# A change to a kernel

A Trainium2 kernel in raw Bass for eight cores. Each change is traced through the code before it is run; then its result is given, and at the end why.

## The inputs

From the reference program:

~~~python
kernel_name = 'mk_xattn_ffn_d1_seqx_r4_cef4a8'
~~~

The reference program's inputs, by name, type and shape, before any split over the cores:

~~~text
x: float32 [16, 256, 512]
ctx_2048: float32 [16, 256, 512]
L0_xattn_Wq: float32 [256, 256]
L0_xattn_bq: float32 [256]
L0_xattn_Wk: float32 [256, 256]
L0_xattn_bk: float32 [256]
L0_xattn_Wv: float32 [256, 256]
L0_xattn_bv: float32 [256]
L0_xattn_Wo: float32 [256, 256]
L0_xattn_bo: float32 [256]
L0_ffn_A: float32 [8, 64, 512]
L0_ffn_B: float32 [8, 512, 64]
L0_ffn_Wr: float32 [8, 512]
L0_ffn_br: float32 [8]
~~~

## The kernel

This version passes the check below. Parts that the changes do not touch are left out, as marked.

~~~python
from contextlib import ExitStack
import concourse.bass as bass
from concourse import mybir
F32 = mybir.dt.float32
F32R = mybir.dt.float32r
ALU = mybir.AluOpType
ACT = mybir.ActivationFunctionType
X_AXIS = mybir.AxisListType.X
P = 128
CORES = 8
ALL_BATCHES, C, T = 16, 256, 512
BATCHES = ALL_BATCHES // CORES
HEADS, KC = 16, 16
SCALE = float(KC) ** -0.5
E, R, D = 8, 64, 512
EPS = 1e-5
CH = C // P
DCH = D // P
QUADS = HEADS // 4
PIECES = T // P
STEPS = QUADS * PIECES
LAG = 6
UNITS = 4 * STEPS
S1_BANKS = 3
# ... lines 25 to 31 stand in the diff
SPARE = 3
NORM = 14
QUAD_NORM = [0, 3, 7, 10]
ROUTE = 10
BLOCKS = T // 32
V_ROW = 3 * (KC + 1) + 32
BANK_TURNS = {
    "side": [("q1", 0), ("k1", 1), ("v0", 1), ("v1", 1), ("out0", 0), ("out1", 0), ("x_turn0", 0), ("x_turn1", 0),
# ... lines 40 to 49 stand in the diff
PE_AT = {
# ... lines 51 to 70 stand in the diff
}
def s1_slot(unit):
    return unit + max(0, (unit - 2) // TURN_EVERY)
# ... lines 74 to 77 left out
def s2_places():
    places, free, last = [], [], {}
    for unit in range(BATCHES * UNITS):
        bank = unit % S2_BANKS if unit < LAST_UNITS else (unit - LAST_UNITS) % (S2_BANKS + 1)
        places.append(bank)
        free.append(last.get(bank))
        last[bank] = unit
    return places, free
S2_PLACE, S2_FREE = s2_places()
def stand_alone(eng, sem):
    eng.sem_inc(sem, 1)
def xattn_experts(nc, x, ctx_in, wq_t, wk_t, wv_t, wo_t, bq, bk, bv, bo, a_t, b_t, wr_t, br, out):
    with ExitStack() as stack:
        def sb(name, shape, dt=F32):
            return stack.enter_context(nc.sbuf_tensor(name, shape, dt))
        def bank(name):
            return stack.enter_context(nc.psum_tensor(name, [P, 512], F32))
        def sem(name):
            return stack.enter_context(nc.semaphore(name))
# ... lines 97 to 103 left out
        wo = sb("wo", [P, CH, C])
        bq_sb = sb("bq_sb", [P, CH])
        bk_sb = sb("bk_sb", [P, CH])
        bv_sb = sb("bv_sb", [P, C])
        bo_sb = sb("bo_sb", [P, CH])
        a_parts = split("a", [P, DCH, E * R])
# ... lines 110 to 116 stand in the diff
        ctx = [sb(f"ctx{b}", [P, CH, T]) for b in range(BATCHES)]
        xn = [sb(f"xn{b}", [P, CH, T]) for b in range(BATCHES)]
        q_hi = sb("q_hi", [P, CH, T], F32R)
        q_lo = sb("q_lo", [P, CH, T], F32R)
        k_hi = sb("k_hi", [P, CH, T], F32R)
# ... lines 122 to 134 left out
        x2 = [part[:, :, :].bitcast(F32) for part in (q_hi, k_hi)]
        xn2 = hidden = sb("row_tiles", [P, CH, T])
        y_out = sb("y_out", [P, CH, T])
        xn2_t_parts = hidden_t_parts = split("turned_rows", [P, CH, DCH, P])
# ... lines 139 to 142 left out
        minus_mean1 = sb("minus_mean1", [P, CH])
        shift1 = sb("shift1", [P, CH])
        stats2 = sb("stats2", [P, CH, 6])
# ... lines 146 to 152 stand in the diff
        exp_logit = sb("exp_logit", [P, CH, E])
        exp_sum = sb("exp_sum", [P, CH, 1])
        weight = sb("weight", [P, CH, 1])
        is_top = sb("is_top", [P, CH, E])
        top_rank = sb("top_rank", [P, CH, E])
        best_rank = sb("best_rank", [P, CH, 1])
        chosen = sb("chosen", [P, CH, E])
        gate = sb("gate", [P, CH, E])
        s1_bank = [bank(f"s1_bank{i}") for i in range(S1_BANKS)]
        s2_bank = [bank(f"s2_bank{i}") for i in range(S2_BANKS)]
# ... lines 163 to 169 stand in the diff
        for n in range(BATCHES * QUADS - 1):
            bank_of[f"max{n}", 0] = s1_bank[turn_slot(n) % S1_BANKS]
        first_weights_in = [sem(f"{name}_in") for name in ("wk", "wq", "wv")]
# ... lines 173 to 181 left out
        passed = sem("passed")
        x_in = [[sem(f"x{b}_in{c}") for c in range(CH)] for b in range(BATCHES)]
        ctx_in_sem = [sem(f"ctx{b}_in") for b in range(BATCHES)]
        x_again_in = [sem(f"x{b}_again_in") for b in range(BATCHES)]
# ... lines 186 to 191 left out
        out_stored = [sem(f"out_stored{t}") for t in range(CH)]
        s1_ready = sem("s1_ready")
        max_done = sem("max_done")
        s2_ready = sem("s2_ready")
        exp_done = sem("exp_done")
        pv_done = sem("pv_done")
        norm_done = sem("norm_done")
# ... lines 199 to 208 left out
        out_ready = sem("out_ready")
        x2_done = sem("x2_done")
        x_turned = sem("x_turned")
# ... lines 212 to 219 stand in the diff
        hidden_t_hi_done = sem("hidden_t_hi_done")
        hidden_t_lo_done = sem("hidden_t_lo_done")
        y_ready = sem("y_ready")
        y_done = sem("y_done")
# ... lines 224 to 227 left out
        stats2_done = sem("stats2_done")
# ... lines 229 to 231 left out
        route_done = sem("route_done")
        exp_logit_done = sem("exp_logit_done")
        def quad_v(q):
            return v_ones[:, q, :, 0:4 * (KC + 1)].rearrange("p s (i k) -> p s i k", k=KC + 1)
        x_view = x.rearrange("b (c p) t -> b p c t", p=P)
# ... lines 237 to 243 stand in the diff
        @block.sync
        def _(sp):
            def load_x(b):
                for c in range(CH):
                    sp.dma_start(xn[b][:, c, :], x_view[b, :, c, :]).then_inc(x_in[b][c], 16)
            def load_ctx(b):
                sp.dma_start(ctx[b][:, :, :], ctx_view[b, :, :, :]).then_inc(ctx_in_sem[b], 16)
            def stack_chunk(b, c):
                if b == 0:
                    sp.wait_ge(k_stack_set[c], 1)
                    sp.wait_ge(q_stack_set[c], 1)
                else:
                    sp.wait_ge(k_stack_set[CH], 2)
                    sp.wait_ge(q_stack_set[CH], 2)
                for name, to, parts, rows in ((f"k{c}", k_stack, (k_hi, k_hi, k_lo), (0, 2, 1)),
                                              (f"q{c}", q_stack, (q_hi, q_hi, q_lo), (0, 1, 2))):
                    sp.wait_ge(qk_hi_done, projected(name, b))
                    for n, part in zip(rows, parts):
                        if part in (k_lo, q_lo):
                            sp.wait_ge(qk_lo_done, projected(name, b))
                        sp.dma_start(to[b][n:P:4, 4 * c:4 * c + 4, :].bitcast(F32),
                                     part[:, c, :].bitcast(F32)).then_inc(stack_in[c], 16)
            def stack_max(n):
                b, q = n // QUADS, n % QUADS
                for m, done in enumerate((max_hi_done, max_lo_done)):
                    sp.wait_ge(done, n + 1)
                    to = q_stack[b][SPARE + 32 * m:P:HALF, 2 * q:2 * q + 2, :]
                    sp.dma_start(to.bitcast(F32), max_rows[:, m, :].bitcast(F32)).then_inc(max_rows_in[q], 16)
            def store(b, t):
# ... lines 273 to 278 stand in the diff
            load_x(0)
            load_ctx(0)
            sp.dma_start(wk_raw[:, :, :], wk_t).then_inc(first_weights_in[0], 16)
            sp.dma_start(wq_raw[:, :, :], wq_t).then_inc(first_weights_in[1], 16)
            load_bias(bk_sb, bk, bk_in)
            load_bias(bq_sb, bq, bq_in)
            sp.dma_start(wv[:, :, :], wv_t).then_inc(first_weights_in[2], 16)
            load_x(1)
            sp.dma_start(bv_sb[:, :], bv.partition_broadcast(P)).then_inc(bv_in, 16)
            def load_later_weights():
                for to, src in later_loads:
                    sp.dma_start(to, src).then_inc(later_weights_in, 16)
                sp.wait_ge(qk_ready, projected("q1", 0))
                sp.wait_ge(v_ready, 2)
                for half in range(2):
                    sp.dma_start(a_raw[half][:, :, :], a_t[:, 2 * half:2 * half + 2, :]).then_inc(a_in, 16)
            def load_b():
                sp.wait_ge(qk_ready, projected("q1", 1))
                sp.wait_ge(v_ready, 4)
                for half in range(2):
                    sp.dma_start(b_raw[half][:, :, :], b_t[:, 2 * half:2 * half + 2, :]).then_inc(b_in, 16)
            def load_x_again(b):
                for c in range(CH):
                    sp.wait_ge(stack_in[c], 2 * 96)
                sp.dma_start(x2[b], x_view[b, :, :, :]).then_inc(x_again_in[b], 16)
# ... lines 304 to 311 left out
            for b in range(BATCHES):
                load_x_again(b)
            stack_max(2)
# ... lines 315 to 325 stand in the diff
            nc.gpsimd.memset(v_ones[:, :, :, :], 0.0).then_inc(ident_set, 1)
            for e in range(E):
                last = nc.gpsimd.memset(rank[:, :, e:e + 1], float(E - e))
            last.then_inc(ident_set, 1)
# ... lines 330 to 333 left out
            for q in range(QUADS):
                last = nc.gpsimd.memset(quad_v(q)[:, :, :, KC:KC + 1], 1.0)
            last.then_inc(ident_set, 1)
            pool.wait_ge(ident_set, 6)
            def bias_v(b, q):
# ... lines 339 to 344 left out
                bias = bv_sb[:, 64 * q:64 * q + 64].rearrange("p (i k) -> p i k", k=KC)
# ... lines 346 to 360 left out
            def layernorm2(batch, c):
                pool.wait_ge(rstd2_done, batch * 2 + (c + 1))
                nc.gpsimd.tensor_scalar(xn2[:, c, :], x2[batch][:, c, :], mean_var2[:, c, 0:1], rstd2[:, c:c + 1],
                                        ALU.subtract, ALU.mult).then_inc(xn2_done, 1)
# ... lines 365 to 419 left out
        def _(act):
# ... lines 421 to 427 left out
            def high_part(batch, name):
                n, chunk = projected(name, batch), int(name[1])
                hi, bias = {"k": (k_hi, bk_sb), "q": (q_hi, bq_sb)}[name[0]]
# ... lines 431 to 433 left out
                nc.scalar.activation(hi[:, chunk, :], bank_of[name, batch][:, :], ACT.Identity,
                                     bias=bias[:, chunk:chunk + 1]).then_inc(qk_hi_done, 1)
                if batch:
                    nc.scalar.activation(second_qk[n - 5], bank_of[name, batch][:, :], ACT.Identity,
                                         bias=bias[:, chunk:chunk + 1]).then_inc(qk_raw_done, 1)
            def v_out(batch, half):
                act.wait_ge(v_ready, batch * 2 + (half + 1))
                if batch * 4 > 0:
                    act.wait_ge(v_ones_done, batch * 4)
                nc.scalar.copy(v_plain[:, 2 * half:2 * half + 2, :].rearrange("p s c -> p (s c)"),
                               bank_of[f"v{half}", batch][:, :]).then_inc(v_plain_done, 1)
            def max_high(n):
                act.wait_ge(max_turned, n + 1)
                if n:
                    act.wait_ge(max_rows_in[(n - 1) % QUADS], 32 * ((n - 1) // QUADS + 1))
# ... lines 449 to 461 stand in the diff
                act.wait_ge(shift1_done, 2)
                nc.scalar.activation(xn[1][:, c, :], xn[1][:, c, :], ACT.Identity, bias=shift1[:, c:c + 1],
                                     scale=rstd1[:, c:c + 1]).then_inc(xn_done, 1)
            def pair_heads(to, raw, kc):
                nc.scalar.copy(to[:, kc, :].rearrange("p (c a m) -> p c a m", c=CH, a=2),
                               raw[:, kc, :].rearrange("p (c m a) -> p c a m", c=CH, a=2)).then_inc(weights_paired, 1)
            def fill_rows(to, value, done):
                wide = to.shape[1] * T
                act.wait_ge(ident_set, 4)
                nc.scalar.activation(to.rearrange("p h t -> p (h t)"), minus_half[:, 0:1].to_broadcast([P, wide]),
                                     ACT.Copy, bias=value, scale=0.0).then_inc(done, 1)
            def split_router():
                act.wait_ge(later_weights_in, 16 * len(later_loads))
                nc.scalar.copy(wr_parts[0][:, :, :], wr_raw[:, :, :]).then_inc(weights_hi_done, 1)
# ... lines 476 to 490 stand in the diff
                    if at == ACT_AT["value_first"]:
                        v_out(0, 1)
                        fill_rows(q_stack[1][:, 4:8, :], 0.0, q_stack_set[CH])
                    for name in PROJECTIONS[1]:
                        if at == ACT_AT[name]:
# ... lines 496 to 502 left out
                    if at in ACT_AT["value_second"]:
                        v_out(1, ACT_AT["value_second"].index(at))
                    if at in ACT_AT["split_b"]:
                        split_half(b_parts, b_raw, ACT_AT["split_b"].index(at), b_in)
                    if at in ACT_AT["x_turn"]:
# ... lines 508 to 517 stand in the diff
                        exps((g - LAG) // STEPS, (g - LAG) % STEPS, i)
            fill_rows(q_stack[0][:, 0:4, :], 0.0, q_stack_set[0])
            for n, (to, raw) in enumerate(((wk, wk_raw), (wq, wq_raw))):
# ... lines 521 to 531 left out
            fill_rows(q_stack[1][:, 0:4, :], 0.0, q_stack_set[CH])
            for g in range(STEPS_ALL + LAG + 1):
# ... lines 534 to 542 stand in the diff
            def set_keys(c):
                nc.vector.memset(k_stack[0][:, 4 * c:4 * c + 4, :].bitcast(F32), 1.0).then_inc(k_stack_set[c], 1)
            def row_max(batch, q, piece, i):
                unit = batch * UNITS + 16 * q + 4 * piece + i
                dve.wait_ge(s1_ready, unit + 1)
                nc.vector.tensor_reduce(neg_max[:, q, i % 2, PIECES * (i // 2) + piece:PIECES * (i // 2) + piece + 1],
                                        s1_bank[s1_slot(unit) % S1_BANKS][:, :], X_AXIS, ALU.max,
                                        negate=True).then_inc(max_done, 1)
# ... lines 551 to 554 left out
            def low_part(name):
                chunk = int(name[1])
                hi, lo, bias = {"k": (k_hi, k_lo, bk_sb), "q": (q_hi, q_lo, bq_sb)}[name[0]]
# ... lines 558 to 584 left out
            def turned_low(batch, parts, name, t, need_sem, need, done):
                dve.wait_ge(need_sem, need)
                hi, lo = (part[:, t, :, :].rearrange("p d r -> p (d r)") for part in parts)
                nc.vector.tensor_tensor(lo, bank_of[f"{name}{t}", batch][:, :], hi, ALU.subtract).then_inc(done, 1)
            def statistics(c, source, stats, done):
                nc.vector.bn_stats(stats[:, c, :], source[:, c, :]).then_inc(done, 1)
            def mean_variance(batch, c, stats, mean_var, done, need):
                dve.wait_ge(done, batch * 4 + need)
                stand_alone(dve, passed)
                nc.vector.bn_aggr(mean_var[:, c, :], stats[:, c, :]).then_inc(done, 1)
# ... lines 595 to 603 left out
            def residual(batch, c):
                dve.wait_ge(out_ready, batch * 2 + (c + 1))
                dve.wait_ge(later_weights_in, 16 * len(later_loads))
                dve.wait_ge(x_again_in[batch], 16)
                nc.vector.scalar_tensor_tensor(
                    out=x2[batch][:, c, :], in0=bank_of[f"out{c}", batch][:, :], scalar=bo_sb[:, c:c + 1],
                    in1=x2[batch][:, c, :], op0=ALU.add, op1=ALU.add).then_inc(x2_done, 1)
            def statistics2(batch, c):
                dve.wait_ge(x2_done, batch * 2 + (c + 1))
                statistics(c, x2[batch], stats2, stats2_done)
# ... lines 614 to 659 stand in the diff
                    bank_of[f"hidden{t}", batch][:, :].rearrange("p (e r) -> p e r", e=E),
                    gate[:, t, :].unsqueeze(2).to_broadcast([P, E, R]), ALU.mult).then_inc(hidden_done, 1)
            def result(batch, t):
                dve.wait_ge(y_ready, batch * 2 + (t + 1))
                if batch > 0:
# ... lines 665 to 670 stand in the diff
                    if g < STEPS_ALL:
                        row_max(g // STEPS, g % STEPS // PIECES, g % PIECES, i)
                    if g % QUADS == 0 and 0 < g <= STEPS_ALL and i == 2:
                        max_low(g // QUADS - 1)
                    if at in DVE_AT["normalise"]:
# ... lines 676 to 682 left out
                    if at in DVE_AT["statistics2"]:
                        statistics2(0, DVE_AT["statistics2"].index(at))
                    if at in DVE_AT["aggregate2"]:
                        c = DVE_AT["aggregate2"].index(at)
                        mean_variance(0, c, stats2, mean_var2, stats2_done, 2 * c + 1)
# ... lines 688 to 706 stand in the diff
            def finish():
# ... lines 708 to 731 stand in the diff
            for c in range(CH):
                mean_variance(0, c, stats1, mean_var1, stats1_done, 2 + c)
# ... lines 734 to 748 left out
        def _(pe):
# ... lines 750 to 753 left out
            def wait_for_slot(slot):
                last = slot - S1_BANKS
# ... lines 756 to 770 left out
            def scores_less_max(batch, s, i):
# ... lines 772 to 776 left out
                unit = batch * UNITS + 4 * s + i
# ... lines 778 to 784 left out
            def probs_times_v(batch, s):
                q, piece = s // PIECES, s % PIECES
                if piece == 0:
                    pe.wait_ge(v_ones_done, batch * 4 + (q + 1))
                    last = QUAD_NORM[q - 1] if q else QUAD_NORM[QUADS - 1] - NORM
                    if batch * NORM + (last + 1) > 0:
                        pe.wait_ge(norm_done, batch * NORM + (last + 1))
                pe.wait_ge(exp_done, batch * UNITS + (4 * s + 4))
                for i in range(4):
                    last = nc.tensor.matmul(pv_bank[32 * i:32 * i + 32, :], v_ones[:, q, piece, (KC + 1) * i:(KC + 1) * i + 32],
                                            probs[:, s % 2, i, :], start=piece == 0, stop=piece == PIECES - 1)
                last.then_inc(pv_done, 1)
            bank_free = {
                ("v0", 0): (qk_lo_done, 1), ("v1", 0): (qk_lo_done, 2), ("k0", 1): (qk_lo_done, 3),
                ("k1", 1): (qk_lo_done, 4), ("q0", 1): (v_plain_done, 1), ("q1", 1): (v_plain_done, 2),
# ... lines 800 to 812 stand in the diff
            }
            def wait_for_bank(name, batch):
                if (name, batch) in bank_free:
                    pe.wait_ge(*bank_free[name, batch])
            def products(chunks):
                return [(part, other, chunk) for part, other in ((0, 0), (0, 1), (1, 0)) for chunk in range(chunks)]
            def project(name, batch, weights, source, c, kc):
                last = nc.tensor.matmul(bank_of[name, batch][:, :], weights[:, kc, P * c:P * c + P],
# ... lines 821 to 829 stand in the diff
                    pe.wait_ge(ctx_in_sem[batch], 16)
                if batch == 0:
# ... lines 832 to 840 left out
            def value(batch, half, n):
                if n == 0:
                    wait_for_bank(f"v{half}", batch)
# ... lines 844 to 846 left out
                for kc in range(CH):
                    last = nc.tensor.matmul(bank_of[f"v{half}", batch][:, C * n:C * n + C], ctx[batch][:, kc, rows],
# ... lines 849 to 851 left out
            def output(batch, c, kc):
# ... lines 853 to 856 left out
                last = nc.tensor.matmul(bank_of[f"out{c}", batch][:, :], wo[:, kc, P * c:P * c + P],
                                        heads[kc][:, :], start=kc == 0, stop=kc == 1)
                if kc == 1:
                    last.then_inc(out_ready, 1)
            def turn_max(n):
# ... lines 862 to 865 left out
                pe.wait_ge(max_done, TURN_EVERY * (n + 1))
                nc.tensor.matmul(bank_of[f"max{n}", 0][0:4 * PIECES, 0:P],
                                 neg_max[:, n % QUADS, :, :].rearrange("p a k -> p (a k)"),
                                 ident[:, :], start=True, stop=True).then_inc(max_turned, 1)
            def turn_x(batch, t):
                wait_for_bank(f"x_turn{t}", batch)
                pe.wait_ge(xn2_done, batch * 2 + (t + 1))
                for d in range(DCH):
# ... lines 874 to 896 stand in the diff
                    pe.wait_ge(weights_lo_done, 3)
                    pe.wait_ge(xn2_t_hi_done, batch * 2 + (t + 1))
                for n in range(3 * unit, 3 * unit + 3):
                    if n == 2 * DCH:
                        pe.wait_ge(xn2_t_lo_done, batch * 2 + (t + 1))
                    part, a_part, d = products(DCH)[n]
                    last = nc.tensor.matmul(bank_of[f"hidden{t}", batch][:, :], xn2_t_parts[part][:, t, d, :],
                                            a_parts[a_part][:, d, :], start=n == 0, stop=n == 11)
                if unit == 3:
                    last.then_inc(hidden_ready, 1)
            def turn_hidden(batch, t):
                wait_for_bank(f"hidden_turn{t}", batch)
                pe.wait_ge(hidden_done, batch * 2 + (t + 1))
                for d in range(DCH):
                    last = nc.tensor.transpose(bank_of[f"hidden_turn{t}", batch][:, P * d:P * d + P],
                                               hidden[:, t, P * d:P * d + P], ident[:, :])
                last.then_inc(hidden_turned, 1)
            def expert_out(batch, t, unit):
                if unit == 0:
                    wait_for_bank(f"y{t}", batch)
                    pe.wait_ge(weights_lo_done, 5)
                    pe.wait_ge(hidden_t_hi_done, batch * 2 + (t + 1))
                for n in range(2 * unit, 2 * unit + 2):
                    if n == 2 * DCH:
                        pe.wait_ge(hidden_t_lo_done, batch * 2 + (t + 1))
                    part, b_part, d = products(DCH)[n]
                    last = nc.tensor.matmul(bank_of[f"y{t}", batch][:, :], hidden_t_parts[part][:, t, d, :],
# ... lines 924 to 929 stand in the diff
                    if at == PE_AT["value_first"][n]:
                        value(0, 1, n)
# ... lines 932 to 939 left out
                for n in range(4):
                    if at == PE_AT["value_second"][n]:
                        value(1, n // 2, n % 2)
                    if at == PE_AT["out"][n]:
# ... lines 944 to 962 stand in the diff
                    for i in range(4) if in_one_run and half == 0 else range(2 * half, 2 * half + 2):
                        if g < STEPS_ALL:
                            scores_for_max(g // STEPS, g % STEPS, i)
                        if 0 <= g - LAG < STEPS_ALL and (half == 0 or not in_one_run):
                            scores_less_max((g - LAG) // STEPS, (g - LAG) % STEPS, i)
                    if half == 0 and 0 <= g - LAG - 1 < STEPS_ALL:
                        probs_times_v((g - LAG - 1) // STEPS, (g - LAG - 1) % STEPS)
                    beside(g, half)
            def finish():
# ... lines 972 to 1000 stand in the diff
                                 start=True, stop=True)
            for c in range(CH):
# ... lines 1003 to 1023 left out
    wo = a["L0_xattn_Wo"].reshape(C, CH, 2, 4, KC).transpose(3, 2, 4, 1, 0).reshape(P, CH, C)
# ... lines 1025 to 1036 left out
    for core in range(CORES):
# ... lines 1038 to 1047 left out
~~~

## The check

Each version is built for the chip and then run in the instruction-level simulator with its race detector on. The run must end, and the outputs must be finite and agree with the reference within bounds. A version can fail by a data race, a semaphore race, a deadlock, NaN or inf, wrong values, a read of memory that it has not written, or a refusal by the build. The simulator fills memory that was never written with NaN and refuses most reads of bytes that still belong to an earlier tile. The race detector takes semaphore waits and drains, with what follows from them, as order. Queue order serves between TensorE's matmuls and transposes, except in the row-tile case below; on another engine it does not order a compute instruction's write after an earlier compute instruction's read, whatever the distance. It also counts as data races, when nothing orders them, two engines on one PSUM bank and 32-partition quadrant, reads included; two matmuls from different row tiles of one tiling mode into one bank and quadrant; and two Pool instructions in which different Q7 cores both read or both write the same 16 partitions, the cores being counted from each operand's start partition. A wait on an engine's compute instruction covers its earlier compute instructions. Most reads of SBUF or PSUM bytes last written under another tensor's name are refused, padding included.

## Change 1, to the kernel above

~~~diff
--- before.py
+++ after.py
@@ -25,7 +25,6 @@
 S2_BANKS = 3
 TURN_EVERY = UNITS // QUADS
 WARM_UPS = 3
-WARM_ROWS, WARM_HIDDEN = 6, 3
 PAIRS = HEADS // 2
 HALF = P // 2
 PARTS = 3
@@ -40,10 +39,11 @@
              ("hidden0", 0), ("hidden_turn1", 0), ("y1", 0)],
     "s2_bank0": [("k0", 0), ("v0", 0), ("q0", 1), ("x_turn0", 1), ("hidden_turn0", 1)],
     "s2_bank1": [("q0", 0), ("v1", 0), ("q1", 1), ("x_turn1", 1), ("hidden_turn1", 1)],
-    "s2_bank2": [("k1", 0), ("k0", 1), ("logits", 1), ("logit_turn", 1)],
-    "s1_bank0": [("logits", 0), ("hidden1", 0), ("y0", 0), ("y0", 1)],
+    "s2_bank2": [("k1", 0), ("k0", 1), ("logits0", 1)],
+    "s1_bank0": [("logits0", 0), ("hidden1", 0), ("y0", 0), ("y0", 1)],
+    "pv_bank": [("logits1", 1)],
     "s1_bank1": [("max7", 0), ("out0", 1), ("hidden0", 1), ("y1", 1)],
-    "s1_bank2": [("logit_turn", 0), ("hidden_turn0", 0), ("out1", 1), ("hidden1", 1)],
+    "s1_bank2": [("logits1", 0), ("hidden_turn0", 0), ("out1", 1), ("hidden1", 1)],
 }
 PROJECTIONS = [["k0", "q0", "k1", "q1"], ["k0", "k1", "q0", "q1"]]
 STEPS_ALL = BATCHES * STEPS
@@ -51,20 +51,19 @@
     "value_first": [(0, 1), (1, 0)], "key0": [(1, 1), (2, 0)], "key1": [(2, 1), (3, 0)], "query0": [(3, 1), (4, 0)],
     "query1": [(4, 1), (5, 0)], "value_second": [(5, 1), (6, 1), (10, 1), (13, 1)],
     "out": [(24, 1), (25, 0), (26, 0), (26, 1)], "x_turn": [(28, 1), (29, 1)],
-    "expert_in0": [(30, 0), (30, 0), (31, 0), (31, 0)], "router": (31, 1), "logit_turn": (32, 0),
+    "expert_in0": [(30, 0), (30, 0), (31, 0), (31, 0)], "router": [(31, 1), (32, 0)],
     "expert_in1": [(32, 1), (32, 1), (33, 0), (33, 0)], "hidden_turn": [(33, 1), (34, 1)],
-    "expert_out0": [(35, 1), (35, 1), (36, 1), (36, 1), (37, 1), (37, 1)],
 }
 ACT_AT = {
     "value_first": (1, 0), "k0": (2, 2), "xn": [(1, 1), (1, 2)], "k1": (3, 2), "q0": (4, 3), "q1": (5, 2),
     "split_router": (5, 3), "value_second": [(7, 4), (14, 0)], "split_a": [(9, 0), (10, 0)],
-    "split_b": [(20, 1), (21, 1)], "x_turn": [(29, 0), (30, 0)], "logits": (32, 1), "logit_exp": (32, 3),
+    "split_b": [(20, 1), (21, 1)], "x_turn": [(29, 0), (30, 0)], "logit_exp": [(32, 2), (32, 4)],
     "hidden_turn": [(34, 0), (35, 0)],
 }
 DVE_AT = {
     "residual": [(25, 2), (27, 0)], "statistics2": [(25, 3), (27, 1)], "aggregate2": [(26, 1), (27, 3)],
-    "x_turn": [(29, 1), (30, 1)], "route_start": (32, 1), "route_choice": (32, 2), "gate": (32, 3),
-    "gate_hidden": [(33, 0), (34, 0)], "hidden_turn": [(34, 1), (35, 1)], "result0": (38, 0),
+    "x_turn": [(29, 1), (30, 1)], "route_start": [(32, 1), (32, 3)], "gate": [(32, 2), (32, 3)],
+    "gate_hidden": [(33, 0), (34, 0)], "hidden_turn": [(34, 1), (35, 1)],
     "turn": [(4 * n + 10, 1) for n in range(BATCHES * QUADS - 1)],
     "normalise": [(11, 1), (15, 1), (19, 1), (23, 1), (27, 2), (31, 1), (35, 1)],
     "turn_back": {(16, 3): 1, (24, 1): 3, (33, 0): 5},
@@ -110,7 +109,7 @@
         b_parts = split("b", [P, DCH, D])
         wr_raw = sb("wr_raw", [P, DCH, E])
         wr_parts = split("wr", [P, DCH, E])
-        br_sb = sb("br_sb", [E, 1])
+        br_sb = sb("br_sb", [P, E])
         ident = sb("ident", [P, P])
         rank = sb("rank", [P, CH, E])
         minus_half = sb("minus_half", [P, CH])
@@ -146,7 +145,6 @@
         mean_var2 = sb("mean_var2", [P, CH, 2])
         var_eps2 = sb("var_eps2", [P, CH])
         rstd2 = sb("rstd2", [P, CH])
-        logits_t = xn2[0:E, 0, 0:CH * P]
         logit = sb("logit", [P, CH, E])
         top = sb("top", [P, CH, 1])
         below_top = sb("below_top", [P, CH, E])
@@ -163,7 +161,7 @@
         s2_bank.append(s1_bank[1])
         pv_bank = bank("pv_bank")
         side_bank = bank("side_bank")
-        banks = {"side": side_bank}
+        banks = {"side": side_bank, "pv_bank": pv_bank}
         banks.update((f"s1_bank{n}", one) for n, one in enumerate(s1_bank))
         banks.update((f"s2_bank{n}", one) for n, one in enumerate(s2_bank[:S2_BANKS]))
         bank_of = {turn: banks[name] for name, turns in BANK_TURNS.items() for turn in turns}
@@ -212,8 +210,6 @@
         xn2_t_hi_done = sem("xn2_t_hi_done")
         xn2_t_lo_done = sem("xn2_t_lo_done")
         logits_ready = sem("logits_ready")
-        logits_t_done = sem("logits_t_done")
-        logit_turned = sem("logit_turned")
         hidden_ready = sem("hidden_ready")
         hidden_done = sem("hidden_done")
         hidden_turned = sem("hidden_turned")
@@ -237,7 +233,7 @@
         ctx_view = ctx_in.rearrange("b (c p) t -> b p c t", p=P)
         out_view = out.rearrange("b (c p) t -> b p c t", p=P)
         a_raw, b_raw = [ctx[0], xn[0]], [ctx[1], xn[1]]
-        later_loads = [(wo[:, :, :], wo_t), (bo_sb[:, :], bo), (wr_raw[:, :, :], wr_t), (br_sb[:, :], br)]
+        later_loads = [(wo[:, :, :], wo_t), (bo_sb[:, :], bo), (wr_raw[:, :, :], wr_t), (br_sb[:, :], br.rearrange("e o -> o e").partition_broadcast(P))]
         def projected(name, batch):
             return batch * 4 + PROJECTIONS[batch].index(name) + 1
         block = stack.enter_context(nc.Block())
@@ -273,6 +269,11 @@
                 sp.wait_ge(y_done, b * 2 + (t + 1))
                 stand_alone(sp, passed)
                 sp.dma_start(out_view[b, :, t, :], y_out[:, t, :]).then_inc(out_stored[t], 16)
+            def store_end(half):
+                sp.wait_ge(y_done, 4 + half)
+                stand_alone(sp, passed)
+                to = slice(T // 2 * half, T // 2 * half + T // 2)
+                sp.dma_start(out_view[1, :, 1, to], y_out[:, 1, to]).then_inc(out_stored[1], 16)
             def load_bias(to, bias, done):
                 for side, half in enumerate(bias.rearrange("(m a) c -> a m c", a=2)[a] for a in range(2)):
                     sp.dma_start(to[HALF * side:HALF * side + HALF, :], half).then_inc(done, 16)
@@ -315,11 +316,13 @@
             load_b()
             for n in range(3, BATCHES * QUADS):
                 stack_max(n)
-            for b in range(BATCHES):
-                for t in range(CH):
-                    store(b, t)
             for t in range(CH):
-                sp.wait_ge(out_stored[t], 16 * BATCHES)
+                store(0, t)
+            store(1, 0)
+            for half in range(2):
+                store_end(half)
+            sp.wait_ge(out_stored[0], 16 * BATCHES)
+            sp.wait_ge(out_stored[1], 16 * (BATCHES + 1))
         @block.gpsimd
         def _(pool):
             nc.gpsimd.memset(ident[:, :], 0.0).then_inc(ident_set, 1)
@@ -449,13 +452,13 @@
                 nc.scalar.copy(max_rows[:, 0, :], bank_of[f"max{n}", 0][0:4 * PIECES, 0:P]).then_inc(max_hi_done, 1)
             def x_turn(batch, t):
                 act.wait_ge(x_turned, batch * 2 + (t + 1))
-                if batch * 2 > 0:
-                    act.wait_ge(y_ready, batch * 2)
+                if batch > 0:
+                    act.wait_ge(y_ready, t + 1)
                 nc.scalar.copy(xn2_t_parts[0][:, t, :, :].rearrange("p d r -> p (d r)"),
                                bank_of[f"x_turn{t}", batch][:, :]).then_inc(xn2_t_hi_done, 1)
             def hidden_turn(batch, t):
                 act.wait_ge(hidden_turned, batch * 2 + (t + 1))
-                act.wait_ge(hidden_ready, batch * 2 + 2)
+                act.wait_ge(hidden_ready, batch * 2 + (t + 1))
                 nc.scalar.copy(hidden_t_parts[0][:, t, :, :].rearrange("p d r -> p (d r)"),
                                bank_of[f"hidden_turn{t}", batch][:, :]).then_inc(hidden_t_hi_done, 1)
             def layernorm1(c):
@@ -476,15 +479,9 @@
             def split_half(parts, raw, half, loaded):
                 act.wait_ge(loaded, 32)
                 nc.scalar.copy(parts[0][:, 2 * half:2 * half + 2, :], raw[half][:, :, :]).then_inc(weights_hi_done, 1)
-            def logits_out(batch):
-                act.wait_ge(logits_ready, batch + 1)
-                if batch > 0:
-                    act.wait_ge(logit_turned, batch)
-                nc.scalar.activation(logits_t[:, :], bank_of["logits", batch][0:E, 0:CH * P], ACT.Identity,
-                                     bias=br_sb[:, 0:1]).then_inc(logits_t_done, 1)
-            def logit_exp(batch):
-                act.wait_ge(route_done, batch * ROUTE + 3)
-                nc.scalar.activation(exp_logit[:, :, :], below_top[:, :, :], ACT.Exp).then_inc(exp_logit_done, 1)
+            def logit_exp(batch, t):
+                act.wait_ge(route_done, (batch * CH + t) * ROUTE + 3)
+                nc.scalar.activation(exp_logit[:, t, :], below_top[:, t, :], ACT.Exp).then_inc(exp_logit_done, 1)
             def step(g):
                 for i in range(5):
                     at = (g, i)
@@ -508,10 +505,8 @@
                         x_turn(0, ACT_AT["x_turn"].index(at))
                     if g % QUADS == 0 and 0 < g <= STEPS_ALL and i == 2:
                         max_high(g // QUADS - 1)
-                    if at == ACT_AT["logits"]:
-                        logits_out(0)
-                    if at == ACT_AT["logit_exp"]:
-                        logit_exp(0)
+                    if at in ACT_AT["logit_exp"]:
+                        logit_exp(0, ACT_AT["logit_exp"].index(at))
                     if at in ACT_AT["hidden_turn"]:
                         hidden_turn(0, ACT_AT["hidden_turn"].index(at))
                     if i < 4 and 0 <= g - LAG < STEPS_ALL:
@@ -534,9 +529,8 @@
                 step(g)
             for t in range(CH):
                 x_turn(1, t)
-            logits_out(1)
-            logit_exp(1)
             for t in range(CH):
+                logit_exp(1, t)
                 hidden_turn(1, t)
         @block.vector
         def _(dve):
@@ -614,46 +608,41 @@
             def layernorm2(batch, c):
                 dve.wait_ge(rstd2_done, batch * 2 + (c + 1))
                 scale_rows(c, xn2, x2[batch], mean_var2, rstd2, xn2_done)
-            def route_start(batch):
-                n = batch * ROUTE
-                wide = [P, CH, E]
-                dve.wait_ge(logit_turned, batch + 1)
-                nc.vector.tensor_copy(logit[:, :, :],
-                                      bank_of["logit_turn", batch][:, 0:CH * E].rearrange("p (t e) -> p t e", t=CH)
-                                      ).then_inc(route_done, 1)
+            def route_start(batch, t):
+                n = (batch * CH + t) * ROUTE
+                wide = [P, E]
+                dve.wait_ge(logits_ready, batch * CH + (t + 1))
+                nc.vector.tensor_tensor(logit[:, t, :], bank_of[f"logits{t}", batch][:, 0:E], br_sb[:, :],
+                                        ALU.add).then_inc(route_done, 1)
                 dve.wait_ge(route_done, n + 1)
-                nc.vector.tensor_reduce(top[:, :, :], logit[:, :, :], X_AXIS, ALU.max).then_inc(route_done, 1)
+                nc.vector.tensor_reduce(top[:, t, :], logit[:, t, :], X_AXIS, ALU.max).then_inc(route_done, 1)
                 dve.wait_ge(route_done, n + 2)
-                nc.vector.tensor_tensor(below_top[:, :, :], logit[:, :, :], top[:, :, :].to_broadcast(wide),
+                nc.vector.tensor_tensor(below_top[:, t, :], logit[:, t, :], top[:, t, :].to_broadcast(wide),
                                         ALU.subtract).then_inc(route_done, 1)
-                nc.vector.tensor_tensor(is_top[:, :, :], logit[:, :, :], top[:, :, :].to_broadcast(wide),
+                nc.vector.tensor_tensor(is_top[:, t, :], logit[:, t, :], top[:, t, :].to_broadcast(wide),
                                         ALU.is_equal).then_inc(route_done, 1)
-            def route_choice(batch):
-                n = batch * ROUTE
-                wide = [P, CH, E]
                 dve.wait_ge(route_done, n + 4)
-                nc.vector.tensor_tensor(top_rank[:, :, :], is_top[:, :, :], rank[:, :, :],
+                nc.vector.tensor_tensor(top_rank[:, t, :], is_top[:, t, :], rank[:, t, :],
                                         ALU.mult).then_inc(route_done, 1)
                 dve.wait_ge(route_done, n + 5)
-                nc.vector.tensor_reduce(best_rank[:, :, :], top_rank[:, :, :], X_AXIS,
+                nc.vector.tensor_reduce(best_rank[:, t, :], top_rank[:, t, :], X_AXIS,
                                         ALU.max).then_inc(route_done, 1)
                 dve.wait_ge(route_done, n + 6)
-                nc.vector.tensor_tensor(chosen[:, :, :], top_rank[:, :, :], best_rank[:, :, :].to_broadcast(wide),
+                nc.vector.tensor_tensor(chosen[:, t, :], top_rank[:, t, :], best_rank[:, t, :].to_broadcast(wide),
                                         ALU.is_equal).then_inc(route_done, 1)
-            def route_gate(batch):
-                n = batch * ROUTE
-                wide = [P, CH, E]
-                dve.wait_ge(exp_logit_done, batch + 1)
-                nc.vector.tensor_reduce(exp_sum[:, :, :], exp_logit[:, :, :], X_AXIS,
+            def route_gate(batch, t):
+                n = (batch * CH + t) * ROUTE
+                dve.wait_ge(exp_logit_done, batch * CH + (t + 1))
+                nc.vector.tensor_reduce(exp_sum[:, t, :], exp_logit[:, t, :], X_AXIS,
                                         ALU.add).then_inc(route_done, 1)
                 dve.wait_ge(route_done, n + 8)
-                nc.vector.reciprocal(weight[:, :, :], exp_sum[:, :, :]).then_inc(route_done, 1)
+                nc.vector.reciprocal(weight[:, t, :], exp_sum[:, t, :]).then_inc(route_done, 1)
                 dve.wait_ge(route_done, n + 9)
                 nc.vector.scalar_tensor_tensor(
-                    out=gate[:, :, :], in0=chosen[:, :, :], scalar=1.0 / R, in1=weight[:, :, :].to_broadcast(wide),
+                    out=gate[:, t, :], in0=chosen[:, t, :], scalar=1.0 / R, in1=weight[:, t, :].to_broadcast([P, E]),
                     op0=ALU.mult, op1=ALU.mult).then_inc(route_done, 1)
             def gate_hidden(batch, t):
-                dve.wait_ge(route_done, batch * ROUTE + ROUTE)
+                dve.wait_ge(route_done, (batch * CH + (t + 1)) * ROUTE)
                 dve.wait_ge(hidden_ready, batch * 2 + (t + 1))
                 nc.vector.tensor_tensor(
                     hidden[:, t, :].rearrange("p (e r) -> p e r", e=E),
@@ -665,6 +654,14 @@
                     dve.wait_ge(out_stored[t], batch * 16)
                 nc.vector.tensor_tensor(y_out[:, t, :], bank_of[f"y{t}", batch][:, :], x2[batch][:, t, :],
                                         ALU.add).then_inc(y_done, 1)
+            def result_end():
+                for half in range(2):
+                    dve.wait_ge(y_ready, 4 + half)
+                    if half == 0:
+                        dve.wait_ge(out_stored[1], 16)
+                    to = slice(T // 2 * half, T // 2 * half + T // 2)
+                    nc.vector.tensor_tensor(y_out[:, 1, to], bank_of["y1", 1][:, to], x2[1][:, 1, to],
+                                            ALU.add).then_inc(y_done, 1)
             def step(g):
                 for i in range(4):
                     at = (g, i)
@@ -688,19 +685,15 @@
                     if at in DVE_AT["x_turn"]:
                         t = DVE_AT["x_turn"].index(at)
                         turned_low(0, xn2_t_parts, "x_turn", t, xn2_t_hi_done, t + 1, xn2_t_lo_done)
-                    if at == DVE_AT["route_start"]:
-                        route_start(0)
-                    if at == DVE_AT["route_choice"]:
-                        route_choice(0)
-                    if at == DVE_AT["gate"]:
-                        route_gate(0)
+                    if at in DVE_AT["route_start"]:
+                        route_start(0, DVE_AT["route_start"].index(at))
+                    if at in DVE_AT["gate"]:
+                        route_gate(0, DVE_AT["gate"].index(at))
                     if at in DVE_AT["gate_hidden"]:
                         gate_hidden(0, DVE_AT["gate_hidden"].index(at))
                     if at in DVE_AT["hidden_turn"]:
                         t = DVE_AT["hidden_turn"].index(at)
                         turned_low(0, hidden_t_parts, "hidden_turn", t, hidden_t_hi_done, t + 1, hidden_t_lo_done)
-                    if at == DVE_AT["result0"]:
-                        result(0, 0)
                     if at in DVE_AT["turn"]:
                         n = DVE_AT["turn"].index(at)
                         turn_quad(n // QUADS, n % QUADS)
@@ -708,24 +701,28 @@
                 turn_quad(1, 3)
                 normalise(1, 3)
                 turn_back(1, 3)
-                for c in range(CH):
-                    residual(1, c)
-                    statistics2(1, c)
-                    mean_variance(1, c, stats2, mean_var2, stats2_done, 2 * c + 1)
-                for c in range(CH):
-                    layernorm2(1, c)
+                residual(1, 0)
+                statistics2(1, 0)
+                mean_variance(1, 0, stats2, mean_var2, stats2_done, 1)
+                residual(1, 1)
+                layernorm2(1, 0)
+                statistics2(1, 1)
+                mean_variance(1, 1, stats2, mean_var2, stats2_done, 3)
+                result(0, 0)
+                turned_low(1, xn2_t_parts, "x_turn", 0, xn2_t_hi_done, 3, xn2_t_lo_done)
+                layernorm2(1, 1)
                 result(0, 1)
+                turned_low(1, xn2_t_parts, "x_turn", 1, xn2_t_hi_done, 4, xn2_t_lo_done)
                 for t in range(CH):
-                    turned_low(1, xn2_t_parts, "x_turn", t, xn2_t_hi_done, t + 3, xn2_t_lo_done)
-                route_start(1)
-                route_choice(1)
-                route_gate(1)
-                for t in range(CH):
-                    gate_hidden(1, t)
-                for t in range(CH):
-                    turned_low(1, hidden_t_parts, "hidden_turn", t, hidden_t_hi_done, t + 3, hidden_t_lo_done)
-                for t in range(CH):
-                    result(1, t)
+                    route_start(1, t)
+                    route_gate(1, t)
+                    if t == 0:
+                        gate_hidden(1, 0)
+                turned_low(1, hidden_t_parts, "hidden_turn", 0, hidden_t_hi_done, 3, hidden_t_lo_done)
+                gate_hidden(1, 1)
+                turned_low(1, hidden_t_parts, "hidden_turn", 1, hidden_t_hi_done, 4, hidden_t_lo_done)
+                result(1, 0)
+                result_end()
             set_keys(0)
             for c in range(CH):
                 statistics1(0, c)
@@ -800,13 +797,14 @@
                 ("v0", 1): (qk_raw_done, 2), ("v1", 1): (v_plain_done, 3),
                 ("out0", 0): (v_plain_done, 4), ("out1", 0): (x2_done, 1), ("x_turn0", 0): (x2_done, 2),
                 ("x_turn1", 0): (xn2_t_lo_done, 1), ("hidden0", 0): (xn2_t_lo_done, 2),
-                ("logits", 0): (max_done, BATCHES * UNITS - 2), ("max7", 0): (max_done, BATCHES * UNITS - 1),
-                ("logit_turn", 0): (max_done, BATCHES * UNITS), ("hidden1", 0): (logits_t_done, 1),
-                ("hidden_turn0", 0): (route_done, 1), ("hidden_turn1", 0): (hidden_done, 1),
+                ("logits0", 0): (max_done, BATCHES * UNITS - 2), ("max7", 0): (max_done, BATCHES * UNITS - 1),
+                ("logits1", 0): (max_done, BATCHES * UNITS), ("hidden1", 0): (route_done, 1),
+                ("hidden_turn0", 0): (route_done, ROUTE + 1), ("hidden_turn1", 0): (hidden_done, 1),
                 ("y0", 0): (hidden_done, 2), ("y1", 0): (hidden_t_lo_done, 2),
                 ("out0", 1): (exp_done, BATCHES * UNITS), ("out1", 1): (hidden_t_lo_done, 1),
                 ("x_turn0", 1): (exp_done, BATCHES * UNITS), ("x_turn1", 1): (exp_done, BATCHES * UNITS),
-                ("logits", 1): (exp_done, BATCHES * UNITS), ("logit_turn", 1): (logits_t_done, 2),
+                ("logits0", 1): (exp_done, BATCHES * UNITS),
+                ("logits1", 1): (norm_done, NORM + (QUAD_NORM[QUADS - 1] + 1)),
                 ("hidden0", 1): (x2_done, 3), ("hidden1", 1): (x2_done, 4),
                 ("hidden_turn0", 1): (xn2_t_lo_done, 3), ("hidden_turn1", 1): (xn2_t_lo_done, 4),
                 ("y0", 1): (y_done, 1), ("y1", 1): (hidden_done, 3),
@@ -821,9 +819,6 @@
                                         source[batch][:, kc, :], start=kc == 0, stop=kc == CH - 1)
                 if kc == CH - 1:
                     last.then_inc(qk_ready, 1)
-            def keep_warm(n):
-                for _ in range(n):
-                    nc.tensor.matmul(pv_bank[:, :], b_parts[0][:, 0, 0:P], a_parts[0][:, 0, :], start=True, stop=True)
             def key(batch, c, kc):
                 if kc == 0:
                     wait_for_bank(f"k{c}", batch)
@@ -874,23 +869,15 @@
                     last = nc.tensor.transpose(bank_of[f"x_turn{t}", batch][:, P * d:P * d + P],
                                                xn2[:, t, P * d:P * d + P], ident[:, :])
                 last.then_inc(x_turned, 1)
-            def router(batch):
-                wait_for_bank("logits", batch)
+            def router(batch, t):
+                wait_for_bank(f"logits{t}", batch)
                 pe.wait_ge(weights_lo_done, 1)
-                pe.wait_ge(xn2_t_lo_done, batch * 2 + 2)
+                pe.wait_ge(xn2_t_lo_done, batch * 2 + (t + 1))
                 for n in range(12):
                     part, w_part, d = products(DCH)[n]
-                    last = nc.tensor.matmul(bank_of["logits", batch][0:E, 0:CH * P], wr_parts[w_part][:, d, :],
-                                            xn2_t_parts[part][:, :, d, :], start=n == 0, stop=n == 11)
+                    last = nc.tensor.matmul(bank_of[f"logits{t}", batch][:, 0:E], xn2_t_parts[part][:, t, d, :],
+                                            wr_parts[w_part][:, d, :], start=n == 0, stop=n == 11)
                 last.then_inc(logits_ready, 1)
-            def turn_logits(batch):
-                wait_for_bank("logit_turn", batch)
-                pe.wait_ge(logits_t_done, batch + 1)
-                stand_alone(pe, passed)
-                for t in range(CH):
-                    last = nc.tensor.transpose(bank_of["logit_turn", batch][:, E * t:E * t + E],
-                                               logits_t[:, P * t:P * t + P], ident[0:E, 0:E])
-                last.then_inc(logit_turned, 1)
             def expert_in(batch, t, unit):
                 if unit == 0:
                     wait_for_bank(f"hidden{t}", batch)
@@ -924,6 +911,16 @@
                                             b_parts[b_part][:, d, :], start=n == 0, stop=n == 11)
                 if unit == 5:
                     last.then_inc(y_ready, 1)
+            def expert_out_end(half):
+                if half == 0:
+                    wait_for_bank("y1", 1)
+                    pe.wait_ge(hidden_t_lo_done, 4)
+                to = slice(T // 2 * half, T // 2 * half + T // 2)
+                for n in range(12):
+                    part, b_part, d = products(DCH)[n]
+                    last = nc.tensor.matmul(bank_of["y1", 1][:, to], hidden_t_parts[part][:, 1, d, :],
+                                            b_parts[b_part][:, d, to], start=n == 0, stop=n == 11)
+                last.then_inc(y_ready, 1)
             def beside(g, half):
                 at = (g, half)
                 for n in range(2):
@@ -944,19 +941,14 @@
                         output(0, n // 2, n % 2)
                 if at in PE_AT["x_turn"]:
                     turn_x(0, PE_AT["x_turn"].index(at))
-                if at == PE_AT["logit_turn"]:
-                    turn_logits(0)
                 for t in range(CH):
                     for unit in range(4):
                         if at == PE_AT[f"expert_in{t}"][unit]:
                             expert_in(0, t, unit)
-                if at == PE_AT["router"]:
-                    router(0)
+                if at in PE_AT["router"]:
+                    router(0, PE_AT["router"].index(at))
                 if at in PE_AT["hidden_turn"]:
                     turn_hidden(0, PE_AT["hidden_turn"].index(at))
-                for unit in range(6):
-                    if at == PE_AT["expert_out0"][unit]:
-                        expert_out(0, 0, unit)
             def step(g):
                 for half in range(2):
                     in_one_run = g >= LAST_STEPS
@@ -972,29 +964,33 @@
                 for c in range(CH):
                     output(1, c, 0)
                 for unit in range(2):
-                    expert_out(0, 1, unit)
+                    expert_out(0, 0, unit)
                 for c in range(CH):
                     output(1, c, 1)
                 for unit in range(2, 6):
+                    expert_out(0, 0, unit)
+                for unit in range(2):
                     expert_out(0, 1, unit)
-                keep_warm(WARM_ROWS)
-                for t in range(CH):
-                    turn_x(1, t)
+                turn_x(1, 0)
+                for unit in range(2, 6):
+                    expert_out(0, 1, unit)
+                expert_in(1, 0, 0)
+                turn_x(1, 1)
+                router(1, 0)
+                for unit in range(1, 4):
+                    expert_in(1, 0, unit)
+                expert_in(1, 1, 0)
+                router(1, 1)
+                turn_hidden(1, 0)
+                for unit in range(1, 4):
+                    expert_in(1, 1, unit)
                 for unit in range(3):
-                    expert_in(1, 0, unit)
-                router(1)
-                expert_in(1, 0, 3)
-                turn_logits(1)
-                for unit in range(4):
-                    expert_in(1, 1, unit)
-                keep_warm(WARM_HIDDEN)
-                turn_hidden(1, 0)
-                expert_out(1, 0, 0)
+                    expert_out(1, 0, unit)
                 turn_hidden(1, 1)
-                for unit in range(1, 6):
+                for unit in range(3, 6):
                     expert_out(1, 0, unit)
-                for unit in range(6):
-                    expert_out(1, 1, unit)
+                expert_out_end(0)
+                expert_out_end(1)
             pe.wait_ge(ident_set, 6)
             for _ in range(WARM_UPS):
                 nc.tensor.matmul(pv_bank[:, :], ident[:, :], v_ones[:, :, :, :].rearrange("p q s v -> p (q s v)")[:, 0:T],
~~~

### Trace

1. Hunks in order.
   - Constants: `WARM_ROWS, WARM_HIDDEN` go. `BANK_TURNS` gets `logits0`/`logits1`, with ("logits1",1) in `pv_bank`; the `logit_turn` entries go. The `PE_AT`, `ACT_AT` and `DVE_AT` tables change.
   - Buffers and semaphores: `br_sb` becomes [P, E]; `logits_t`, `logits_t_done` and `logit_turned` go; `banks` gains `pv_bank`; `br` is broadcast in `later_loads`.
   - SP: `store_end(half)`; `out_stored[1]` ends at 48.
   - ACT: new waits in `x_turn` and `hidden_turn`; `logits_out` goes; `logit_exp` is per t.
   - DVE: routing per t; `result_end` in column halves; `finish` reordered.
   - PE: `bank_free` entries, `router` per t, `turn_logits` and `keep_warm` removed, `expert_out_end(half)`, `finish` reordered.

2. `br_sb`. Old: [E,1] loaded from `br`, so `br` is [E,1]. New: "e o -> o e" gives [1,E], then `partition_broadcast(P)`. The result is [P,E], or [P,1,E] if the method prepends a dim; the shape of `bv`, its other use, is in left-out lines. E stays contiguous. This cannot be settled from the print; no fault is claimed. The reader is DVE in `route_start`, and DVE has already waited `later_weights_in, 16 * len(later_loads)` in `residual`; the list still has 4 entries. The bytes are landed.

3. Router operands. Output [:, 0:E] in one bank, stationary `xn2_t_parts[part][:, t, d, :]` (128 columns, as `expert_in` uses it), moving `wr_parts[w_part][:, d, :]` (128 x 8). The contraction is the same with sides swapped, giving [token, expert] directly, which makes the transposes unnecessary. The bias add on DVE has one PSUM input and one SBUF input, which the Trainium skill allows (at most one tensor input from PSUM).

4. `route_done` counts. Per (batch, t): 7 in `route_start`, 3 in `route_gate`, matching ROUTE=10. DVE order at step 32: start0 (1..7), gate0 (8..10), start1 (11..17), gate1 (18..20), because the start test precedes the gate test at (32,3). `logit_exp(0,0)` waits 3, `logit_exp(0,1)` waits 13, `gate_hidden(0,0)` waits 10, `gate_hidden(0,1)` waits 20. For batch 1, t=1: n=30, exp waits 33, gate ends at 40. Consistent.

5. Banks in batch 0. `hidden1` on s1_bank0 waits `route_done` 1, the add that reads `logits0`. `hidden_turn0` on s1_bank2 waits ROUTE+1=11, the add that reads `logits1`. `logits1` on s1_bank2 waits max_done 128, the last row max. All released by the reader.

6. ("logits1",1) in `pv_bank`: does DVE still read the last quad? `probs_times_v` for batch 1, quad 0 waits 14+(10-14)+1=11, meaning that index 10 frees quad 3. The new entry is 14+10+1=25, the same point for batch 1, and `finish` runs `turn_quad(1, 3)` earlier. Closed by that entry.

7. Shared rows `turned_rows`. `x_turn(1,t)` overwrites t's rows read by `expert_out(0,t)`; `act.wait_ge(y_ready, t + 1)` follows that reader for t=0 (1) and t=1 (2). `hidden_turn(1,0)` now waits hidden_ready 3 rather than 4. Could a router still read t=0? It also waits hidden_turned 3, and `turn_hidden(1, 0)` is issued after both routers and `expert_in(1,0,3)`; matmuls complete in program order. Closed.

8. `row_tiles` (`xn2`, `hidden`). `layernorm2(1,0)` overwrites hidden of batch 0; DVE had waited hidden_t_hi_done 2 at (35,1), behind hidden_turned 2. `gate_hidden(1,0)` waits hidden_ready 3, after both `turn_x(1,·)`. Ordered.

9. Statistics: batch 1 counts go 5 (stats), 6 (aggregate), 7, 8; waits are 4+1 and 4+3. `layernorm2(1,0)` now precedes `statistics2(1,1)`; it needs rstd2_done 3, whose producer is not printed. The per-chunk count suggests no dependence on chunk 1, but that line is unseen.

10. Deadlock walk through `finish`. PE `turn_x(1,0)` needs layernorm2(1,0), which needs out_ready 3 already issued. `router(1,0)` needs xn2_t_lo_done 3, behind ACT with y_ready 1. `router(1,1)` needs 4, behind `result(0,1)` with y_ready 2, issued earlier. `turn_hidden(1,0)` needs hidden_done 3: exp_logit_done 3, route_done 30, hidden_ready 3, all obtainable. ACT then runs hidden_turn(1,0) before logit_exp(1,1); DVE gate1 waits exp_logit_done 4 with nothing circular. `turn_hidden(1,1)` needs hidden_done 4, given hidden_ready 4 from `expert_in(1,1,3)` ahead of it. No cycle found in printed lines.

11. Output stage counts. y_ready: 1, 2 for batch 0, 3 for y0 of batch 1, 4 and 5 for the halves. y_done: 1, 2, 3, then 4 and 5. `store_end` waits 4+half; `out_stored[1]` totals 16+16+16=48, the final wait. The split in y_out columns is 0:256 and 256:512, disjoint.

12. Bank of the split. ("y1",1) is in s1_bank1, one [P,512] fp32 bank, so both halves lie in the same bank and all four quadrants. Half 0: PE waits hidden_done 3 (the read of `hidden0` by `gate_hidden(1,0)`) and hidden_t_lo_done 4, issues 12 matmuls into `[:, 0:256]`, and increments y_ready to 4. Half 1: `if half == 0:` guards every wait, so 12 more matmuls into `[:, 256:512]` follow at once.

13. Does anything hold DVE until half 1 finishes? `dve.wait_ge(y_ready, 4 + half)` is met at 4 for half 0; `out_stored[1]` 16 comes from the batch 0 store. DVE then reads `bank_of["y1", 1][:, to]` columns 0:256. Does anything hold PE's half 1 until that read ends? It would need a wait on y_done 4; PE has none after `expert_out_end(0)`. Disjoint columns do not help: the Trainium skill states that a TensorE write and a VectorE read on one bank and quadrant collide even at disjoint columns. The pair is unordered in both directions.

14. Values at that place: half 1's first matmul has start, clearing only written-bits of the bank; half 0 is complete, so its data remain. The fault is the access conflict, not the sum.

15. Weighing. Routing, aliases and counts close; the shape of the `br` broadcast and the unseen rstd2 producer are small residual doubts. The s1_bank1 pair in `expert_out_end(1)` and `result_end` half 0 has no ordering on any schedule, so the forecast is a data race as a PSUM bank conflict at the end of batch 1.

Verdict before the run: it fails with a data race (chance of passing: 4 in 100).

### Result

The version failed with a data race.

~~~text
PsumBankConflict: PSUM bank conflict (core 0): DVE READ(s1_bank1) and the earlier PE WRITE(s1_bank1) both use PSUM bank 1, partitions 0-31, and nothing orders them: the earlier instruction is PE instruction #623 and engine DVE is only synchronized with PE instructions through #611.
Prior Instruction I-2285 :  PE Matmult out=[dt.float32@s1_bank1_set+256:[[512, 128], [1, 256]]] in=[dt.float32r@b_hi_set+1792:[[2048, 128], [1, 256]], dt.float32r@turned_rows_lo_set+896:[[1024, 128], [1, 128]]] start_tensor_calc=False stop_tensor_calc=True tile_size=(128, 128) tile_position=(0, 0)  update:S[y_ready]++1
Current Instruction I-1231 : DVE TensorTensor wait:S[out_stored1]>=16 out=[dt.float32@y_out_set+512:[[1024, 128], [1, 256]]] in=[dt.float32@s1_bank1_set:[[512, 128], [1, 256]], dt.float32@k_hi_set+512:[[1024, 128], [1, 256]]] op=AluOpType.add  update:S[y_done]++1
~~~

## Trying a fix

Steps 12 and 13 found it: PE #623 is half 1's last matmul (`s1_bank1` +256, `y_ready` to 5), while DVE's half 0 read is synchronized only through #611. Half 1 needs another bank; `s2_bank0` is free once `hidden_t_lo_done` reaches 4, which half 0 already awaits.

~~~diff
--- before.py
+++ after.py
@@ -38,5 +38,5 @@
     "side": [("q1", 0), ("k1", 1), ("v0", 1), ("v1", 1), ("out0", 0), ("out1", 0), ("x_turn0", 0), ("x_turn1", 0),
              ("hidden0", 0), ("hidden_turn1", 0), ("y1", 0)],
-    "s2_bank0": [("k0", 0), ("v0", 0), ("q0", 1), ("x_turn0", 1), ("hidden_turn0", 1)],
+    "s2_bank0": [("k0", 0), ("v0", 0), ("q0", 1), ("x_turn0", 1), ("hidden_turn0", 1), ("y1_end", 1)],
     "s2_bank1": [("q0", 0), ("v1", 0), ("q1", 1), ("x_turn1", 1), ("hidden_turn1", 1)],
     "s2_bank2": [("k1", 0), ("k0", 1), ("logits0", 1)],
@@ -661,5 +661,5 @@
                         dve.wait_ge(out_stored[1], 16)
                     to = slice(T // 2 * half, T // 2 * half + T // 2)
-                    nc.vector.tensor_tensor(y_out[:, 1, to], bank_of["y1", 1][:, to], x2[1][:, 1, to],
+                    nc.vector.tensor_tensor(y_out[:, 1, to], bank_of[("y1", "y1_end")[half], 1][:, to], x2[1][:, 1, to],
                                             ALU.add).then_inc(y_done, 1)
             def step(g):
@@ -919,5 +919,5 @@
                 for n in range(12):
                     part, b_part, d = products(DCH)[n]
-                    last = nc.tensor.matmul(bank_of["y1", 1][:, to], hidden_t_parts[part][:, 1, d, :],
+                    last = nc.tensor.matmul(bank_of[("y1", "y1_end")[half], 1][:, to], hidden_t_parts[part][:, 1, d, :],
                                             b_parts[b_part][:, d, to], start=n == 0, stop=n == 11)
                 last.then_inc(y_ready, 1)
~~~

DVE reads half 0 from `s1_bank1` while PE fills `s2_bank0`, so the two streams share no bank. The last readers of `hidden_turn0` precede `hidden_t_lo_done` 4 on DVE, and its ACT copy precedes them through `hidden_t_hi_done`. No count changes and no bank is added. The remaining risk is a fault in the last read or the two stores, which the first run did not reach; their counts add up. Chance of passing: 91 in 100.

The patched version passed the check.

The run confirms that the patched version ends without a race and with right values; it was not run on a chip. The patch cures the fault: half 0's read and half 1's writes no longer share a bank. It adds no wait and keeps the overlap and the column split. `("y1_end", 1)` has no `bank_free` entry, so its safety rests on PE's earlier `hidden_t_lo_done` waits coming first.

## Why change 1 failed

The deciding rule, on the Trainium skill's PSUM page and in the check, is that a TensorE write and a VectorE read on one bank and quadrant need an order, whatever the columns. By that page, where the two overlap in time a chip raises `PSUM_COLLISION` and the read mostly returns wrong data (not run).

Before the change, `expert_out(1, 1, unit)` raised `y_ready` once, at unit 5, after the tile's last matmul, and no PE write followed.

The trace in hindsight. The forecast was right, and by the real cause. Steps 12 and 13 decided it and hold.

Step 2 (the shape of the `br` broadcast) and step 9 (the producer of `rstd2_done`) rested on left-out lines. The patched version keeps both unchanged and passes, so they do not fail the check. Step 10's claim of no cycle covered printed lines only; the run of the patched version ends with the same order of work and no added wait.

To carry over. When one PSUM tile's result is split into column halves so that one engine can read the first while TensorE writes the second, check that the halves lie in different banks, since disjoint columns of one bank and quadrant still collide.
